# Rescheduling the next chunk's preparation in the compressed-interaction tower: PE job plan, sync DMA order, GpSimd order, and the first layer-1 products moved to VectorE

A Trainium2 kernel in raw Bass, reviewed for correctness before it was run.

## The reference

~~~python
import numpy as np
import jax
import jax.numpy as jnp
def _softmax(x, axis=-1):
    return jax.nn.softmax(x, axis=axis)
def _gelu(x):
    return jax.nn.gelu(x, approximate=True)
def _silu(x):
    return jax.nn.silu(x)
def _sigmoid(x):
    return jax.nn.sigmoid(x)
def _layernorm(x, axis=-1, eps=1e-05):
    m = jnp.mean(x, axis=axis, keepdims=True)
    v = jnp.var(x, axis=axis, keepdims=True)
    return (x - m) / jnp.sqrt(v + eps)
def _scatter_add(tgt, idx, src, axis=0):
    return tgt.at[idx].add(src)
def _segment_sum(src, seg, n):
    return jax.ops.segment_sum(src, seg, n)
kernel_name = 'mk_dlrm_tower_d1_rec_r8_58edbe'
def setup_inputs(seed: int=0):
    np.random.seed(seed)
    _w = jnp.asarray
    def _rec_inputs():
        import jax
        import jax.numpy as jnp
        _tk = jax.random.key(seed)
        dense_ctx = jax.random.normal(jax.random.fold_in(_tk, 190), (1024, 16), jnp.float32)
        ids = jnp.stack([jax.random.randint(jax.random.fold_in(_tk, 200 + f), (1024,), 0, v, jnp.int32) for f, v in enumerate([1000, 1000, 1000, 1250, 12500, 125000, 125000, 1250, 1000, 1250, 1250, 125000, 1000, 1000, 12500, 125000, 12500, 125000, 125000, 12500, 1250, 1000, 125000, 1000, 1000, 12500, 1250, 1000, 12500, 1000, 1000, 1000])], axis=1)
        tbl_0 = 0.05 * jax.random.normal(jax.random.fold_in(_tk, 500 + 0), (1000, 16), jnp.float32)
        tbl_1 = 0.05 * jax.random.normal(jax.random.fold_in(_tk, 500 + 1), (1000, 16), jnp.float32)
        tbl_2 = 0.05 * jax.random.normal(jax.random.fold_in(_tk, 500 + 2), (1000, 16), jnp.float32)
        tbl_3 = 0.05 * jax.random.normal(jax.random.fold_in(_tk, 500 + 3), (1250, 16), jnp.float32)
        tbl_4 = 0.05 * jax.random.normal(jax.random.fold_in(_tk, 500 + 4), (12500, 16), jnp.float32)
        tbl_5 = 0.05 * jax.random.normal(jax.random.fold_in(_tk, 500 + 5), (125000, 16), jnp.float32)
        tbl_6 = 0.05 * jax.random.normal(jax.random.fold_in(_tk, 500 + 6), (125000, 16), jnp.float32)
        tbl_7 = 0.05 * jax.random.normal(jax.random.fold_in(_tk, 500 + 7), (1250, 16), jnp.float32)
        tbl_8 = 0.05 * jax.random.normal(jax.random.fold_in(_tk, 500 + 8), (1000, 16), jnp.float32)
        tbl_9 = 0.05 * jax.random.normal(jax.random.fold_in(_tk, 500 + 9), (1250, 16), jnp.float32)
        tbl_10 = 0.05 * jax.random.normal(jax.random.fold_in(_tk, 500 + 10), (1250, 16), jnp.float32)
        tbl_11 = 0.05 * jax.random.normal(jax.random.fold_in(_tk, 500 + 11), (125000, 16), jnp.float32)
        tbl_12 = 0.05 * jax.random.normal(jax.random.fold_in(_tk, 500 + 12), (1000, 16), jnp.float32)
        tbl_13 = 0.05 * jax.random.normal(jax.random.fold_in(_tk, 500 + 13), (1000, 16), jnp.float32)
        tbl_14 = 0.05 * jax.random.normal(jax.random.fold_in(_tk, 500 + 14), (12500, 16), jnp.float32)
        tbl_15 = 0.05 * jax.random.normal(jax.random.fold_in(_tk, 500 + 15), (125000, 16), jnp.float32)
        tbl_16 = 0.05 * jax.random.normal(jax.random.fold_in(_tk, 500 + 16), (12500, 16), jnp.float32)
        tbl_17 = 0.05 * jax.random.normal(jax.random.fold_in(_tk, 500 + 17), (125000, 16), jnp.float32)
        tbl_18 = 0.05 * jax.random.normal(jax.random.fold_in(_tk, 500 + 18), (125000, 16), jnp.float32)
        tbl_19 = 0.05 * jax.random.normal(jax.random.fold_in(_tk, 500 + 19), (12500, 16), jnp.float32)
        tbl_20 = 0.05 * jax.random.normal(jax.random.fold_in(_tk, 500 + 20), (1250, 16), jnp.float32)
        tbl_21 = 0.05 * jax.random.normal(jax.random.fold_in(_tk, 500 + 21), (1000, 16), jnp.float32)
        tbl_22 = 0.05 * jax.random.normal(jax.random.fold_in(_tk, 500 + 22), (125000, 16), jnp.float32)
        tbl_23 = 0.05 * jax.random.normal(jax.random.fold_in(_tk, 500 + 23), (1000, 16), jnp.float32)
        tbl_24 = 0.05 * jax.random.normal(jax.random.fold_in(_tk, 500 + 24), (1000, 16), jnp.float32)
        tbl_25 = 0.05 * jax.random.normal(jax.random.fold_in(_tk, 500 + 25), (12500, 16), jnp.float32)
        tbl_26 = 0.05 * jax.random.normal(jax.random.fold_in(_tk, 500 + 26), (1250, 16), jnp.float32)
        tbl_27 = 0.05 * jax.random.normal(jax.random.fold_in(_tk, 500 + 27), (1000, 16), jnp.float32)
        tbl_28 = 0.05 * jax.random.normal(jax.random.fold_in(_tk, 500 + 28), (12500, 16), jnp.float32)
        tbl_29 = 0.05 * jax.random.normal(jax.random.fold_in(_tk, 500 + 29), (1000, 16), jnp.float32)
        tbl_30 = 0.05 * jax.random.normal(jax.random.fold_in(_tk, 500 + 30), (1000, 16), jnp.float32)
        tbl_31 = 0.05 * jax.random.normal(jax.random.fold_in(_tk, 500 + 31), (1000, 16), jnp.float32)
        _rk = jax.random.fold_in(_tk, 7)
        W_top1 = 0.0693375 * jax.random.normal(jax.random.fold_in(_tk, 801), (208, 512), jnp.float32)
        W_top2 = 0.0441942 * jax.random.normal(jax.random.fold_in(_tk, 802), (512, 256), jnp.float32)
        W_top3 = 0.0625 * jax.random.normal(jax.random.fold_in(_tk, 803), (256, 1), jnp.float32)
        b_top1 = jnp.zeros((512,), jnp.float32)
        b_top2 = jnp.zeros((256,), jnp.float32)
        return (dense_ctx, ids, tbl_0, tbl_1, tbl_2, tbl_3, tbl_4, tbl_5, tbl_6, tbl_7, tbl_8, tbl_9, tbl_10, tbl_11, tbl_12, tbl_13, tbl_14, tbl_15, tbl_16, tbl_17, tbl_18, tbl_19, tbl_20, tbl_21, tbl_22, tbl_23, tbl_24, tbl_25, tbl_26, tbl_27, tbl_28, tbl_29, tbl_30, tbl_31, W_top1, b_top1, W_top2, b_top2, W_top3)
    dense_ctx, ids, tbl_0, tbl_1, tbl_2, tbl_3, tbl_4, tbl_5, tbl_6, tbl_7, tbl_8, tbl_9, tbl_10, tbl_11, tbl_12, tbl_13, tbl_14, tbl_15, tbl_16, tbl_17, tbl_18, tbl_19, tbl_20, tbl_21, tbl_22, tbl_23, tbl_24, tbl_25, tbl_26, tbl_27, tbl_28, tbl_29, tbl_30, tbl_31, W_top1, b_top1, W_top2, b_top2, W_top3 = _rec_inputs()
    def _L0_rec_setup():
        import jax, jax.numpy as jnp
        import numpy as np
        B, M, D = (2048, 32, 16)
        LAYERS = [64, 64, 64]
        key = jax.random.key(seed)
        ks = jax.random.split(key, 4)
        inp = {'embeddings': jax.random.normal(ks[0], (B, M, D), dtype=jnp.float32)}
        hk_1 = M
        for i, hk in enumerate(LAYERS):
            scale = (2.0 / (M * hk_1 + hk)) ** 0.5
            inp[f'W{i}'] = jax.random.normal(ks[i + 1], (M, hk_1, hk), dtype=jnp.float32) * scale
            hk_1 = hk
        return inp
    _L0_rec_all = _L0_rec_setup()
    _L0_rec_in = {k: v for k, v in _L0_rec_all.items() if k in ('W0', 'W1', 'W2')}
    del _L0_rec_all
    return {'dense_ctx': dense_ctx, 'ids': ids, 'tbl_0': tbl_0, 'tbl_1': tbl_1, 'tbl_2': tbl_2, 'tbl_3': tbl_3, 'tbl_4': tbl_4, 'tbl_5': tbl_5, 'tbl_6': tbl_6, 'tbl_7': tbl_7, 'tbl_8': tbl_8, 'tbl_9': tbl_9, 'tbl_10': tbl_10, 'tbl_11': tbl_11, 'tbl_12': tbl_12, 'tbl_13': tbl_13, 'tbl_14': tbl_14, 'tbl_15': tbl_15, 'tbl_16': tbl_16, 'tbl_17': tbl_17, 'tbl_18': tbl_18, 'tbl_19': tbl_19, 'tbl_20': tbl_20, 'tbl_21': tbl_21, 'tbl_22': tbl_22, 'tbl_23': tbl_23, 'tbl_24': tbl_24, 'tbl_25': tbl_25, 'tbl_26': tbl_26, 'tbl_27': tbl_27, 'tbl_28': tbl_28, 'tbl_29': tbl_29, 'tbl_30': tbl_30, 'tbl_31': tbl_31, 'W_top1': W_top1, 'b_top1': b_top1, 'W_top2': W_top2, 'b_top2': b_top2, 'W_top3': W_top3, 'L0_rec_W0': _L0_rec_in['W0'], 'L0_rec_W1': _L0_rec_in['W1'], 'L0_rec_W2': _L0_rec_in['W2']}
def reference(dense_ctx, ids, tbl_0, tbl_1, tbl_2, tbl_3, tbl_4, tbl_5, tbl_6, tbl_7, tbl_8, tbl_9, tbl_10, tbl_11, tbl_12, tbl_13, tbl_14, tbl_15, tbl_16, tbl_17, tbl_18, tbl_19, tbl_20, tbl_21, tbl_22, tbl_23, tbl_24, tbl_25, tbl_26, tbl_27, tbl_28, tbl_29, tbl_30, tbl_31, W_top1, b_top1, W_top2, b_top2, W_top3, L0_rec_W0, L0_rec_W1, L0_rec_W2):
    import jax
    import jax.numpy as jnp
    def _L0_rec_ref(embeddings, W0, W1, W2):
        import jax, jax.numpy as jnp
        import numpy as np
        B, M, D = (2048, 32, 16)
        LAYERS = [64, 64, 64]
        x0 = embeddings
        xk = x0
        outs = []
        for W in (W0, W1, W2):
            xk = jax.nn.relu(jnp.einsum('bmd,bhd,mhk->bkd', x0, xk, W))
            outs.append(jnp.sum(xk, axis=2))
        return jnp.concatenate(outs, axis=1)
    e = jnp.stack([tbl_0[ids[:, 0]], tbl_1[ids[:, 1]], tbl_2[ids[:, 2]], tbl_3[ids[:, 3]], tbl_4[ids[:, 4]], tbl_5[ids[:, 5]], tbl_6[ids[:, 6]], tbl_7[ids[:, 7]], tbl_8[ids[:, 8]], tbl_9[ids[:, 9]], tbl_10[ids[:, 10]], tbl_11[ids[:, 11]], tbl_12[ids[:, 12]], tbl_13[ids[:, 13]], tbl_14[ids[:, 14]], tbl_15[ids[:, 15]], tbl_16[ids[:, 16]], tbl_17[ids[:, 17]], tbl_18[ids[:, 18]], tbl_19[ids[:, 19]], tbl_20[ids[:, 20]], tbl_21[ids[:, 21]], tbl_22[ids[:, 22]], tbl_23[ids[:, 23]], tbl_24[ids[:, 24]], tbl_25[ids[:, 25]], tbl_26[ids[:, 26]], tbl_27[ids[:, 27]], tbl_28[ids[:, 28]], tbl_29[ids[:, 29]], tbl_30[ids[:, 30]], tbl_31[ids[:, 31]]], axis=1)
    z = _L0_rec_ref(e, L0_rec_W0, L0_rec_W1, L0_rec_W2)
    z = z.reshape(z.shape[0], -1)
    h = jnp.concatenate([z, dense_ctx], axis=1)
    h = jnp.maximum(h @ W_top1 + b_top1, 0.0)
    h = jnp.maximum(h @ W_top2 + b_top2, 0.0)
    y = h @ W_top3
    return y
_drawn_inputs = setup_inputs
def setup_inputs(seed=0):
    import zlib
    import numpy as np
    out = dict(_drawn_inputs(seed))
    spreads = {'b_top1': (0.0, 2.0), 'b_top2': (0.0, 0.8)}
    factors = {'tbl_0': 8.0,
     'tbl_1': 8.0,
     'tbl_2': 8.0,
     'tbl_3': 8.0,
     'tbl_4': 8.0,
     'tbl_5': 8.0,
     'tbl_6': 8.0,
     'tbl_7': 8.0,
     'tbl_8': 8.0,
     'tbl_9': 8.0,
     'tbl_10': 8.0,
     'tbl_11': 8.0,
     'tbl_12': 8.0,
     'tbl_13': 8.0,
     'tbl_14': 8.0,
     'tbl_15': 8.0,
     'tbl_16': 8.0,
     'tbl_17': 8.0,
     'tbl_18': 8.0,
     'tbl_19': 8.0,
     'tbl_20': 8.0,
     'tbl_21': 8.0,
     'tbl_22': 8.0,
     'tbl_23': 8.0,
     'tbl_24': 8.0,
     'tbl_25': 8.0,
     'tbl_26': 8.0,
     'tbl_27': 8.0,
     'tbl_28': 8.0,
     'tbl_29': 8.0,
     'tbl_30': 8.0,
     'tbl_31': 8.0,
     'L0_rec_W0': 3.628,
     'L0_rec_W1': 8.0,
     'L0_rec_W2': 8.0,
     'dense_ctx': 7.79}
    for name, (base, spread) in spreads.items():
        noise = np.random.default_rng([zlib.crc32(name.encode()), seed]).standard_normal(out[name].shape)
        drawn = base * np.exp(spread * noise) if base else spread * noise
        out[name] = jnp.asarray(drawn.astype(out[name].dtype))
    for name, factor in factors.items():
        out[name] = (out[name] * factor).astype(out[name].dtype)
    return out
~~~

## The kernel before

This version passed the check below.

~~~python
import concourse.bass as bass
from concourse import mybir
from contextlib import ExitStack
B, M, D, K = 1024, 32, 16, 64
P = 128
CHUNKS = B // P
COLS = D * P
HALF = COLS // 2
BLK = HALF // 2
TILES = M * K // P
STEPS = TILES // 2
DMA_STEPS = (0, 2, 4, 6)
PE_STEPS = tuple(s for s in range(STEPS) if s not in DMA_STEPS)
SHIFTS = 4
L1_TILES = M // 2 // SHIFTS + 1
L1_LAST = M // 2
SLOTS = 4
H1, H2 = 512, 256
QUART = COLS // 4
LATE = 8
SPREADS = 4 * len(PE_STEPS)
def spread_times():
    times = []
    for j in range(SPREADS):
        s = PE_STEPS[j // 4]
        at = max([2 * s + 3] + [t + 1 for t in times[-1:]])
        assert at <= 16 + 2 * s - 2
        times.append(at)
    return times
TIMES = spread_times()
HEAD = sum(t < TILES for t in TIMES)
def head(q):
    return {TIMES[j]: [("spread", q, j)] for j in range(HEAD)}
def tail(q):
    return {TIMES[j] - TILES: [("spread", q, j)] for j in range(HEAD, SPREADS)}
def spread_at(j):
    return 2 * PE_STEPS[j // 4] + j % 4 // 2, j % 2
def with_next(at, extra):
    at = {k: list(v) for k, v in at.items()}
    for pos, job in extra:
        at.setdefault(pos, []).append(job)
    return at
AFTER = max([TIMES[j] - TILES for j in range(HEAD, SPREADS)], default=-1) + 1
PLAN = [tail(0),
        with_next(head(1), [(12, ("parts", 0)), (13, ("parts", 1)), (14, ("x0", 0)), (15, ("x0", 1))]),
        with_next(tail(1), [(AFTER, ("parts", 2)), (AFTER + 1, ("parts", 3)),
                            (AFTER + 2, ("x0", 2)), (AFTER + 3, ("x0", 3))]),
        head(0)]
PLAN_LAST = [tail(0), head(1), tail(1), {}]
def in_order(plan):
    return [job for at in plan for k in sorted(at) for job in at[k]]
JOBS = in_order(PLAN)
JOBS_LAST = in_order(PLAN_LAST)
JOBS_FIRST = [("parts", i) for i in range(4)] + [("x0", i) for i in range(4)] + \
             [("spread", 0, j) for j in range(HEAD)]
assert len(JOBS) % 2 == 0
def build(nc, ids, tables, dense_t, ident, select, w0a, w0b, w1, w2, wt1, bt1, wt2, bt2, wt3, out):
    fp32, bf16, i32 = mybir.dt.float32, mybir.dt.bfloat16, mybir.dt.int32
    ALU = mybir.AluOpType
    ACT = mybir.ActivationFunctionType
    with ExitStack() as ctx:
        def sb(name, shape, dt=fp32):
            return ctx.enter_context(nc.sbuf_tensor(name, shape, dt))
        def ps(name, shape):
            return ctx.enter_context(nc.psum_tensor(name, shape, fp32))
        def sem(name):
            return ctx.enter_context(nc.semaphore(name))
        scratch = nc.dram_tensor("x0_scratch", (CHUNKS, 2 * M, COLS), fp32, kind="Internal").ap()
        ids_all = sb("ids_all", [P, CHUNKS + 1, M], i32)
        idx = sb("idx", [P, M], i32)
        rows = sb("rows", [P, M * D])
        rest = sb("rest", [P, M * D])
        parts = sb("parts", [P, 3, M * D], bf16)
        x0rep = sb("x0rep", [P, COLS])
        x0parts = sb("x0parts", [3 * M, COLS], bf16)
        x0shift = sb("x0shift", [P, L1_TILES, HALF])
        spread = sb("spread", [P, TILES, HALF])
        prod = sb("prod", [P, SLOTS, 2, HALF])
        prod1 = sb("prod1", [P, L1_TILES, HALF])
        w_1 = sb("w_1", [P, L1_TILES, K])
        w_1b = sb("w_1b", [P, L1_TILES, K])
        w_2 = sb("w_2", [P, TILES, K])
        w_3 = sb("w_3", [P, TILES, K])
        identb = sb("identb", [P, P], bf16)
        sel = sb("sel", [3 * M, 2 * len(PE_STEPS) + 1, P], bf16)
        relu_out = [sb(f"relu_out{l}", [P, BLK]) for l in range(3)]
        half_sum = sb("half_sum", [P, 2 * P])
        pair_sum = sb("pair_sum", [P, 3, P])
        last_sum = sb("last_sum", [P, P])
        z = sb("z", [P, 3, B])
        b_1 = sb("b_1", [P, H1 // P])
        b_2 = sb("b_2", [P, H2 // P])
        w_top3 = sb("w_top3", [P, H2 // P])
        y = x0rep[0:1, 0:B]
        w_top1 = sb("w_top1", [P, 3, H1])
        w_topd = sb("w_topd", [D, H1])
        w_top2 = sb("w_top2", [P, H1 // P, H2])
        dense = sb("dense", [D, B])
        h_1 = [prod[:, 2 * i, :, :].rearrange("p a n -> p (a n)").rearrange("p (t n) -> p t n", n=BLK)
               for i in range(2)]
        h_2 = [prod[:, 2 * i + 1, 0, :].rearrange("p (t n) -> p t n", n=BLK) for i in range(2)]
        SEL = 2 * len(PE_STEPS)
        flat = prod[:, :, :, :].rearrange("p s a n -> p (s a n)")
        sel_f32 = flat[0:3 * M, 0:(SEL + 1) * P]
        identf = flat[:, (SEL + 1) * P:(SEL + 2) * P]
        acc = [ps(f"acc{i}", [P, BLK]) for i in range(2)]
        staged = [ps(f"staged{i}", [P, BLK]) for i in range(2)]
        x1 = ps("x1", [P, HALF])
        x2 = ps("x2", [P, HALF])
        ids_in = sem("ids_in")
        consts_in = sem("consts_in")
        w1_in = sem("w1_in")
        w23_in = sem("w23_in")
        small_in = sem("small_in")
        tower_in = sem("tower_in")
        ids_padded = sem("ids_padded")
        idx_set = sem("idx_set")
        gathered = sem("gathered")
        split = sem("split")
        cast_done = sem("cast_done")
        w1_zeroed = sem("w1_zeroed")
        w1_folded = sem("w1_folded")
        filled = sem("filled")
        emptied = sem("emptied")
        scratch_in = [sem(f"scratch_in{i}") for i in range(2)]
        shift_in = sem("shift_in")
        spread_in = {s: sem(f"spread_in{s}") for s in DMA_STEPS}
        prod1_ready = sem("prod1_ready")
        prod1_free = sem("prod1_free")
        prod_ready = sem("prod_ready")
        prod_free = sem("prod_free")
        x1_ready = sem("x1_ready")
        x2_ready = sem("x2_ready")
        relu_ready = [sem(f"relu_ready{l}") for l in range(3)]
        relu_free = [sem(f"relu_free{l}") for l in range(3)]
        summed = sem("summed")
        passed = sem("passed")
        h1_mm, h1_out, h2_mm, h2_out = sem("h1_mm"), sem("h1_out"), sem("h2_mm"), sem("h2_out")
        y_mm, y_out, stored = sem("y_mm"), sem("y_out"), sem("stored")
        def job_no(c, job, jobs=JOBS):
            return len(JOBS_FIRST) + len(JOBS) * c + jobs.index(job)
        def spread_done(c, q, s, jobs):
            j = 4 * PE_STEPS.index(s) + 3
            if q == 1 or j >= HEAD:
                return 2 + job_no(c, ("spread", q, j), jobs) + 1
            if isinstance(c, int) and c == 0:
                return 2 + JOBS_FIRST.index(("spread", 0, j)) + 1
            return 2 + job_no(c - 1, ("spread", 0, j)) + 1
        def x0parts_done(c, i):
            if isinstance(c, int) and c == 0:
                return 2 + JOBS_FIRST.index(("parts", i)) + 1
            return 2 + job_no(c - 1, ("parts", i)) + 1
        FIRST_SUMS, SUMS = 1, 9
        block = ctx.enter_context(nc.Block())
        @block.sync
        def _(sp):
            def held(semaphore, value):
                sp.wait_ge(semaphore, value)
                sp.sem_inc(passed, 1)
            sp.dma_start(ids_all[:, 0:CHUNKS, :], ids.rearrange("(c p) m -> p c m", p=P)).then_inc(ids_in, 16)
            sp.dma_start(identf, ident).then_inc(consts_in, 16)
            sp.dma_start(sel_f32.rearrange("p (t n) -> p t n", n=P),
                         select).then_inc(consts_in, 16)
            sp.dma_start(w_1[:, 0:4, :], w0a[:, 0:4, :]).then_inc(w1_in, 16)
            sp.dma_start(w_1[0:L1_LAST, 4, :], w0a[0:L1_LAST, 4, :]).then_inc(w1_in, 16)
            sp.wait_ge(w1_zeroed, 1)
            sp.dma_start(w_1b[M:P, 0, :], w0b[M:P, 0, :]).then_inc(w1_in, 16)
            sp.dma_start(w_1b[:, 1:4, :], w0b[:, 1:4, :]).then_inc(w1_in, 16)
            sp.dma_start(w_1b[0:L1_LAST, 4, :], w0b[0:L1_LAST, 4, :]).then_inc(w1_in, 16)
            for w_sb, w_dram in ((w_2, w1), (w_3, w2)):
                for a in range(2):
                    sp.dma_start(w_sb[K * a:K * a + K, :, :],
                                 w_dram.rearrange("(t a) h k -> a h t k", a=2)[a]).then_inc(w23_in, 16)
            sp.dma_start(b_1[:, :], bt1.rearrange("(t p) -> p t", p=P), allow_slow_non_contiguous=True).then_inc(small_in, 16)
            sp.dma_start(b_2[:, :], bt2.rearrange("(t p) -> p t", p=P), allow_slow_non_contiguous=True).then_inc(small_in, 16)
            sp.dma_start(w_top3[:, :], wt3.rearrange("(t p) o -> p (t o)", p=P), allow_slow_non_contiguous=True).then_inc(small_in, 16)
            def store_x0(c, q, done):
                held(emptied, done)
                sp.dma_start(scratch[c, :, q * HALF:(q + 1) * HALF],
                             x0rep[0:2 * M, q * HALF:(q + 1) * HALF]).then_inc(scratch_in[q], 16)
            def load_shifts(c, q, pair):
                held(scratch_in[q], 16 * (c + 1))
                if not (isinstance(pair, int) and pair == 0):
                    held(prod1_ready, L1_TILES * pair)
                for g in range(SHIFTS):
                    at = scratch[c, g, q * HALF:(q + 1) * HALF]
                    src = bass.AP(tensor=at.tensor, offset=at.offset,
                                  ap=[[COLS, M], [SHIFTS * COLS, 4], [1, HALF]])
                    sp.dma_start(x0shift[M * g:M * g + M, 0:4, :], src).then_inc(shift_in, 16)
                sp.dma_start(x0shift[0:L1_LAST, 4, :],
                             scratch[c, M // 2:M // 2 + L1_LAST, q * HALF:(q + 1) * HALF]).then_inc(shift_in, 16)
            def load_spread(c, q, first_step):
                held(scratch_in[q], 16 * (c + 1))
                for s in DMA_STEPS:
                    if first_step is not None:
                        held(prod_ready, first_step + s + 1)
                    for a in range(2):
                        at = scratch[c, 4 * s + a, q * HALF:(q + 1) * HALF]
                        src = bass.AP(tensor=at.tensor, offset=at.offset,
                                      ap=[[0, K], [2 * COLS, 2], [1, HALF]])
                        sp.dma_start(spread[K * a:K * a + K, 2 * s:2 * s + 2, :], src).then_inc(spread_in[s], 16)
            def load_tower():
                for a in range(2):
                    sp.dma_start(w_top1[K * a:K * a + K, :, :],
                                 wt1[0:3 * K, :].rearrange("(l p) n -> p l n", p=K)).then_inc(tower_in, 16)
                sp.dma_start(w_topd[:, :], wt1[3 * K:3 * K + D, :]).then_inc(tower_in, 16)
                sp.dma_start(w_top2[:, :, :], wt2.rearrange("(t p) n -> p t n", p=P)).then_inc(tower_in, 16)
                sp.dma_start(dense[:, :], dense_t).then_inc(tower_in, 16)
            store_x0(0, 0, 2 + 6)
            load_shifts(0, 0, 0)
            load_spread(0, 0, None)
            store_x0(0, 1, 2 + 8)
            load_shifts(0, 1, 1)
            load_tower()
            with sp.Fori(0, CHUNKS - 1) as c:
                load_spread(c, 1, 4 * STEPS * c + STEPS)
                store_x0(c + 1, 0, 2 + job_no(c, ("x0", 1)) + 1)
                load_shifts(c + 1, 0, 2 * c + 2)
                store_x0(c + 1, 1, 2 + job_no(c, ("x0", 3)) + 1)
                load_shifts(c + 1, 1, 2 * c + 3)
                load_spread(c + 1, 0, 4 * STEPS * c + 3 * STEPS)
            load_spread(CHUNKS - 1, 1, 4 * STEPS * (CHUNKS - 1) + STEPS)
            sp.wait_ge(y_out, 2)
            sp.dma_start(out.rearrange("b o -> o b"), y[:, :]).then_inc(stored, 16)
            sp.wait_ge(stored, 16)
        @block.gpsimd
        def _(pool):
            def held(semaphore, value):
                pool.wait_ge(semaphore, value)
                pool.sem_inc(passed, 1)
            def set_idx(c):
                nc.gpsimd.tensor_copy(idx[:, :], ids_all[:, c, :]).then_inc(idx_set, 1)
            def gather(fields):
                for m in fields:
                    nc.gpsimd.indirect_dma_start(
                        rows[:, m * D:(m + 1) * D], None, tables[m],
                        bass.IndirectOffsetOnAxis(ap=idx[:, m:m + 1], axis=0)).then_inc(gathered, 16)
            def split_rows(c, parts_read=0, first=False):
                held(gathered, 16 * M * (c + 1))
                if not first:
                    held(filled, parts_read)
                nc.gpsimd.tensor_copy(parts[:, 0, :], rows[:, :]).then_inc(split, 1)
                pool.wait_ge(split, 4 * c + 1)
                nc.gpsimd.tensor_tensor(rest[:, :], rows[:, :], parts[:, 0, :], ALU.subtract).then_inc(split, 1)
                held(split, 4 * c + 2)
                nc.gpsimd.tensor_copy(parts[:, 1, :], rest[:, :]).then_inc(split, 1)
                pool.wait_ge(split, 4 * c + 3)
                nc.gpsimd.tensor_tensor(parts[:, 2, :], rest[:, :], parts[:, 1, :], ALU.subtract).then_inc(split, 1)
            def layer_1(c, q, x0_done):
                pair = 2 * c + q
                pool.wait_ge(emptied, x0_done)
                pool.wait_ge(shift_in, 16 * (SHIFTS + 1) * (pair + 1))
                for j in range(L1_TILES):
                    n = P if j < L1_TILES - 1 else L1_LAST
                    pool.wait_ge(prod1_free, L1_TILES * pair + j + 1)
                    nc.gpsimd.tensor_tensor(prod1[0:n, j, :], x0rep[0:n, q * HALF:(q + 1) * HALF],
                                            x0shift[0:n, j, :], ALU.mult).then_inc(prod1_ready, 1)
            def sum_d(c, q, layer, so_far):
                r = relu_out[layer]
                pair = 2 * c + q
                pool.wait_ge(summed, so_far)
                pool.wait_ge(relu_ready[layer], pair + (2 if layer == 2 else 1))
                nc.gpsimd.tensor_tensor(half_sum[:, :], r[:, 0:2 * P], r[:, 2 * P:4 * P],
                                        ALU.add).then_inc(relu_free[layer], 1)
                pool.wait_ge(relu_free[layer], pair + 2)
                to = pair_sum[:, layer, :] if q == 0 else last_sum[:, :]
                nc.gpsimd.tensor_tensor(to, half_sum[:, 0:P], half_sum[:, P:2 * P], ALU.add).then_inc(summed, 1)
                if q == 1:
                    held(summed, so_far + 1)
                    nc.gpsimd.tensor_tensor(z[:, layer, bass.ts(c, P)], pair_sum[:, layer, :],
                                            last_sum[:, :], ALU.add).then_inc(summed, 1)
            pool.sem_inc(relu_free[0], 1)
            pool.sem_inc(relu_free[1], 1)
            pool.sem_inc(relu_free[2], 1)
            nc.gpsimd.memset(ids_all[:, CHUNKS, :], 0).then_inc(ids_padded, 1)
            pool.wait_ge(ids_padded, 1)
            pool.wait_ge(ids_in, 16)
            set_idx(0)
            pool.wait_ge(idx_set, 1)
            gather(range(M))
            split_rows(0, first=True)
            set_idx(1)
            pool.wait_ge(idx_set, 2)
            pool.wait_ge(split, 4)
            gather(range(M - LATE))
            layer_1(0, 0, 2 + 6)
            sum_d(0, 0, 0, 0)
            def chunk(c, last):
                sums = FIRST_SUMS + SUMS * c
                x0_done = 2 + 8 if isinstance(c, int) and c == 0 else \
                    2 + len(JOBS_FIRST) + len(JOBS) * (c - 1) + JOBS.index(("x0", 3)) + 1
                layer_1(c, 1, x0_done)
                if not last:
                    gather(range(M - LATE, M))
                    split_rows(c + 1, parts_read=len(JOBS_FIRST) + len(JOBS) * c)
                sum_d(c, 0, 1, sums)
                sum_d(c, 1, 0, sums + 1)
                if not last:
                    layer_1(c + 1, 0, 2 + job_no(c, ("x0", 1)) + 1)
                sum_d(c, 0, 2, sums + 3)
                if not last:
                    set_idx(c + 2)
                    held(idx_set, c + 3)
                    held(split, 4 * (c + 2))
                    gather(range(M - LATE))
                sum_d(c, 1, 1, sums + 4)
                if not last:
                    sum_d(c + 1, 0, 0, sums + 6)
                    sum_d(c, 1, 2, sums + 7)
                else:
                    sum_d(c, 1, 2, sums + 6)
            with pool.Fori(0, CHUNKS - 1) as c:
                chunk(c, False)
            chunk(CHUNKS - 1, True)
            pool.wait_ge(gathered, 16 * (M * CHUNKS + M - LATE))
        @block.vector
        def _(dve):
            nc.vector.memset(w_1b[0:M, 0, :], 0.0).then_inc(w1_zeroed, 1)
            dve.wait_ge(consts_in, 32)
            nc.vector.tensor_copy(identb[:, :], identf).then_inc(cast_done, 1)
            nc.vector.tensor_copy(sel[:, :, :].rearrange("p t n -> p (t n)"), sel_f32).then_inc(cast_done, 1)
            dve.wait_ge(w1_in, 80)
            dve.wait_ge(w1_zeroed, 1)
            nc.vector.tensor_tensor(w_1[:, 0:4, :], w_1[:, 0:4, :], w_1b[:, 0:4, :], ALU.add).then_inc(w1_folded, 1)
            nc.vector.tensor_tensor(w_1[0:L1_LAST, 4, :], w_1[0:L1_LAST, 4, :], w_1b[0:L1_LAST, 4, :],
                                    ALU.add).then_inc(w1_folded, 1)
            dve.wait_ge(cast_done, 2)
            def products(n, s, x):
                dve.wait_ge(prod_free, n + 1)
                nc.vector.tensor_tensor(prod[:, s % SLOTS, :, :], spread[:, 2 * s:2 * s + 2, :],
                                        x[:, :].rearrange("p (a n) -> p a n", a=1).to_broadcast([P, 2, HALF]),
                                        ALU.mult).then_inc(prod_ready, 1)
            def chunk(c, jobs):
                for q in range(2):
                    n = 4 * STEPS * c + 2 * STEPS * q
                    dve.wait_ge(x1_ready, 2 * c + q + 1)
                    for s in range(STEPS):
                        if s in DMA_STEPS:
                            dve.wait_ge(spread_in[s], 32 * (2 * c + q + 1))
                        else:
                            dve.wait_ge(emptied, spread_done(c, q, s, jobs))
                        products(n + s, s, x1)
                    dve.wait_ge(x2_ready, 2 * c + q + 1)
                    for s in range(STEPS):
                        products(n + STEPS + s, s, x2)
            with dve.Fori(0, CHUNKS - 1) as c:
                chunk(c, JOBS)
            chunk(CHUNKS - 1, JOBS_LAST)
        @block.scalar
        def _(act):
            act.sem_inc(emptied, 2)
            act.sem_inc(relu_ready[2], 1)
            def empty(n, bank, job):
                src = staged[bank % 2]
                act.wait_ge(filled, n + 1)
                if job[0] == "spread":
                    t, blk = spread_at(job[2])
                    nc.scalar.activation(spread[:, t, blk * BLK:(blk + 1) * BLK], src[:, :],
                                         ACT.Copy).then_inc(emptied, 1)
                elif job[0] == "x0":
                    i = job[1]
                    nc.scalar.activation(x0rep[:, i * QUART:(i + 1) * QUART], src[:, :],
                                         ACT.Copy).then_inc(emptied, 1)
                else:
                    i = job[1]
                    nc.scalar.activation(x0parts[:, i * QUART:(i + 1) * QUART],
                                         src[0:3 * M, 0:QUART // 2].bitcast(bf16), ACT.Copy).then_inc(emptied, 1)
            def twice(bank, to, ready, layer, pair):
                for blk in range(2):
                    for half in range(2):
                        last = nc.scalar.activation(to[K * half:K * half + K, blk * BLK:(blk + 1) * BLK],
                                                    acc[bank][K * blk:K * blk + K, :], ACT.Relu)
                last.then_inc(ready, 1)
                once(bank, layer, pair)
            def once(bank, layer, pair):
                act.wait_ge(relu_free[layer], pair + 1)
                nc.scalar.activation(relu_out[layer][:, :], acc[bank][:, :], ACT.Relu).then_inc(relu_ready[layer], 1)
            def contracted(c, stage):
                act.wait_ge(prod_free, SLOTS + 4 * STEPS * c + STEPS * (stage + 1))
            def contracted_1(pair):
                act.wait_ge(prod1_free, L1_TILES * (pair + 2))
            for n, job in enumerate(JOBS_FIRST):
                empty(n, n, job)
            contracted_1(0)
            twice(1, x1, x1_ready, 0, 0)
            def chunk(c, plan, last):
                base, k = len(JOBS_FIRST) + len(JOBS) * c, 0
                def stage_jobs(at):
                    nonlocal k
                    for pos in sorted(at):
                        for job in at[pos]:
                            if job in (("x0", 0), ("x0", 2)):
                                q = job[1] // 2
                                act.wait_ge(prod1_ready, L1_TILES * (2 * c + q + 1))
                                act.wait_ge(scratch_in[q], 16 * (c + 1))
                            empty(base + k, len(JOBS_FIRST) + k, job)
                            k += 1
                stage_jobs(plan[0])
                contracted(c, 0)
                twice(0, x2, x2_ready, 1, 2 * c)
                contracted_1(2 * c + 1)
                twice(1, x1, x1_ready, 0, 2 * c + 1)
                stage_jobs(plan[1])
                contracted(c, 1)
                once(0, 2, 2 * c)
                stage_jobs(plan[2])
                contracted(c, 2)
                twice(1, x2, x2_ready, 1, 2 * c + 1)
                if not last:
                    contracted_1(2 * c + 2)
                    twice(0, x1, x1_ready, 0, 2 * c + 2)
                stage_jobs(plan[3])
                contracted(c, 3)
                once(0 if last else 1, 2, 2 * c + 1)
            with act.Fori(0, CHUNKS - 1) as c:
                chunk(c, PLAN, False)
            chunk(CHUNKS - 1, PLAN_LAST, True)
            act.wait_ge(small_in, 48)
            for i in range(2):
                act.wait_ge(h1_mm, i + 1)
                for t in range(H1 // P):
                    last = nc.scalar.activation(h_1[i][:, t, :], (x1, x2)[t // 2][:, (t % 2) * BLK:(t % 2 + 1) * BLK],
                                                ACT.Relu, bias=b_1[:, t:t + 1])
                last.then_inc(h1_out, 1)
                act.wait_ge(h2_mm, i + 1)
                for t in range(H2 // P):
                    last = nc.scalar.activation(h_2[i][:, t, :], acc[t][:, :], ACT.Relu, bias=b_2[:, t:t + 1])
                last.then_inc(h2_out, 1)
                act.wait_ge(y_mm, i + 1)
                nc.scalar.activation(y[:, i * BLK:(i + 1) * BLK], staged[i][0:1, :], ACT.Copy).then_inc(y_out, 1)
        @block.tensor
        def _(pe):
            pe.sem_inc(prod1_free, L1_TILES)
            pe.sem_inc(prod_free, SLOTS)
            def job_matmuls(c, n, bank, job):
                to = staged[bank % 2]
                if job == ("parts", 0):
                    pe.wait_ge(split, 4 * (c + 1))
                if job[0] == "x0":
                    pe.wait_ge(emptied, x0parts_done(c, job[1]))
                pe.wait_ge(emptied, n + 1)
                if job[0] == "spread":
                    _, q, j = job
                    col = q * HALF + (j % 2) * BLK
                    nc.tensor.matmul(to[:, :], sel[:, j // 2, :], x0parts[:, col:col + BLK],
                                     start=True, stop=True).then_inc(filled, 1)
                elif job[0] == "x0":
                    nc.tensor.matmul(to[:, :], sel[:, SEL, :], x0parts[:, job[1] * QUART:(job[1] + 1) * QUART],
                                     start=True, stop=True).then_inc(filled, 1)
                else:
                    for i in range(4):
                        d = 4 * job[1] + i
                        src = parts[:, 0, d:d + 1]
                        three = bass.AP(tensor=src.tensor, offset=src.offset,
                                        ap=[list(src.ap[0]), [D, 3 * M]])
                        last = nc.tensor.transpose(to[0:3 * M, i * P // 2:(i + 1) * P // 2].bitcast(bf16), three,
                                                   identb[:, :])
                    last.then_inc(filled, 1)
            def contract(bank, w, moving, start, stop):
                for blk in range(2):
                    last = nc.tensor.matmul(acc[bank][K * blk:K * blk + K, :], w,
                                            moving[:, blk * BLK:(blk + 1) * BLK], start=start, stop=stop)
                return last
            def layer_1(c, q, bank):
                for j in range(L1_TILES):
                    n = P if j < L1_TILES - 1 else L1_LAST
                    pe.wait_ge(prod1_ready, L1_TILES * (2 * c + q) + j + 1)
                    contract(bank, w_1[0:n, j, :], prod1[0:n, j, :], j == 0,
                             j == L1_TILES - 1).then_inc(prod1_free, 1)
            def layer(c, n, bank, w, at, base, k):
                for i in range(TILES):
                    if i % 2 == 0:
                        pe.wait_ge(prod_ready, n + i // 2 + 1)
                    last = contract(bank, w[:, i, :], prod[:, i // 2 % SLOTS, i % 2, :], i == 0, i == TILES - 1)
                    if i % 2 == 1:
                        last.then_inc(prod_free, 1)
                    for job in at.get(i, ()):
                        job_matmuls(c + 1, base + k, len(JOBS_FIRST) + k, job)
                        k += 1
                return k
            pe.wait_ge(consts_in, 32)
            pe.wait_ge(cast_done, 2)
            for n, job in enumerate(JOBS_FIRST):
                job_matmuls(0, n, n, job)
            pe.wait_ge(w1_folded, 2)
            layer_1(0, 0, 1)
            pe.wait_ge(w23_in, 64)
            def chunk(c, plan, last):
                base = len(JOBS_FIRST) + len(JOBS) * c
                n = 4 * STEPS * c
                pe.wait_ge(relu_ready[0], 2 * c + 1)
                k = layer(c, n, 0, w_2, plan[0], base, 0)
                pe.wait_ge(relu_ready[2], 2 * c + 1)
                layer_1(c, 1, 1)
                pe.wait_ge(relu_ready[1], 2 * c + 1)
                k = layer(c, n + STEPS, 0, w_3, plan[1], base, k)
                pe.wait_ge(relu_ready[0], 2 * c + 2)
                k = layer(c, n + 2 * STEPS, 1, w_2, plan[2], base, k)
                pe.wait_ge(relu_ready[2], 2 * c + 2)
                if not last:
                    layer_1(c + 1, 0, 0)
                    pe.wait_ge(emptied, x0parts_done(c + 1, 3))
                    pe.wait_ge(relu_ready[1], 2 * c + 2)
                layer(c, n + 3 * STEPS, 0 if last else 1, w_3, plan[3], base, k)
            with pe.Fori(0, CHUNKS - 1) as c:
                chunk(c, PLAN, False)
            chunk(CHUNKS - 1, PLAN_LAST, True)
            pe.wait_ge(tower_in, 80)
            pe.wait_ge(small_in, 48)
            pe.wait_ge(summed, FIRST_SUMS + SUMS * CHUNKS - 1)
            for i in range(2):
                if i:
                    pe.wait_ge(h1_out, i)
                cols = slice(i * BLK, (i + 1) * BLK)
                for t in range(H1 // P):
                    to = (x1, x2)[t // 2][:, (t % 2) * BLK:(t % 2 + 1) * BLK]
                    for l in range(3):
                        nc.tensor.matmul(to, w_top1[:, l, t * P:(t + 1) * P], z[:, l, cols],
                                         start=l == 0, stop=False)
                    last = nc.tensor.matmul(to, w_topd[:, t * P:(t + 1) * P], dense[:, cols], start=False, stop=True)
                last.then_inc(h1_mm, 1)
                pe.wait_ge(h1_out, i + 1)
                if i:
                    pe.wait_ge(h2_out, i)
                for t in range(H2 // P):
                    for s in range(H1 // P):
                        last = nc.tensor.matmul(acc[t][:, :], w_top2[:, s, t * P:(t + 1) * P], h_1[i][:, s, :],
                                                start=s == 0, stop=s == H1 // P - 1)
                last.then_inc(h2_mm, 1)
                pe.wait_ge(h2_out, i + 1)
                for s in range(H2 // P):
                    last = nc.tensor.matmul(staged[i][0:1, :], w_top3[:, s:s + 1], h_2[i][:, s, :],
                                            start=s == 0, stop=s == H2 // P - 1)
                last.then_inc(y_mm, 1)
def kernel(**inputs):
    import numpy as np
    import concourse.bacc as bacc
    from concourse.bass_utils import run_bass_kernel_spmd
    nc = bacc.Bacc("TRN2", target_bir_lowering=False, num_devices=1)
    arrays = {}
    def give(name, a):
        arrays[name] = np.ascontiguousarray(a)
        return nc.dram_tensor(name, arrays[name].shape, mybir.dt.from_np(arrays[name].dtype),
                              kind="ExternalInput").ap()
    w0 = np.asarray(inputs["L0_rec_W0"])
    g, m, j = np.meshgrid(np.arange(SHIFTS), np.arange(M), np.arange(L1_TILES), indexing="ij")
    h = (m + SHIFTS * j + g) % M
    tiles = [2 * s + a for s in PE_STEPS for a in range(2)]
    select = np.zeros((3, M, len(tiles) + 1, 2, K), np.float32)
    for i, t in enumerate(tiles):
        for a in range(2):
            select[:, 2 * t + a, i, a, :] = 1.0
    select[:, :, -1] = np.tile(np.eye(M, dtype=np.float32), (1, P // M)).reshape(M, 2, K)
    args = [give("ids", inputs["ids"]),
            [give(f"tbl_{i}", inputs[f"tbl_{i}"]) for i in range(M)],
            give("dense_t", np.asarray(inputs["dense_ctx"]).T),
            give("ident", np.eye(P, dtype=np.float32)),
            give("select", select.reshape(3 * M, len(tiles) + 1, P)),
            give("w0a", w0[m, h].reshape(P, L1_TILES, K)),
            give("w0b", w0[h, m].reshape(P, L1_TILES, K)),
            give("w1", inputs["L0_rec_W1"]), give("w2", inputs["L0_rec_W2"]),
            give("wt1", inputs["W_top1"]), give("bt1", inputs["b_top1"]),
            give("wt2", inputs["W_top2"]), give("bt2", inputs["b_top2"]),
            give("wt3", inputs["W_top3"])]
    out = nc.dram_tensor("y_out_dram", (B, 1), mybir.dt.float32, kind="ExternalOutput").ap()
    build(nc, *args, out)
    r = run_bass_kernel_spmd(nc, [arrays], core_ids=[0])
    return r.results[0]["y_out_dram"]
~~~

## The change

The change starts the next chunk's x0 preparation earlier. Its first two transposes and replications move from the end of the second contraction stage to positions 5 to 8. The sync queue then stores that half and loads its shifts between the early and late spread loads. GpSimd sets indices sooner, and issues the following gathers in two groups. VectorE takes over the very first set of layer-1 products, which it can compute while it has nothing else to do.

~~~diff
--- before.py
+++ after.py
@@ -9,16 +9,18 @@
 BLK = HALF // 2
 TILES = M * K // P
 STEPS = TILES // 2
 DMA_STEPS = (0, 2, 4, 6)
+EARLY_STEPS = tuple(s for s in DMA_STEPS if s < 4)
+LATE_STEPS = tuple(s for s in DMA_STEPS if s >= 4)
 PE_STEPS = tuple(s for s in range(STEPS) if s not in DMA_STEPS)
 SHIFTS = 4
 L1_TILES = M // 2 // SHIFTS + 1
 L1_LAST = M // 2
 SLOTS = 4
 H1, H2 = 512, 256
 QUART = COLS // 4
-LATE = 8
+SOON, LATE = 12, 8
 SPREADS = 4 * len(PE_STEPS)
 def spread_times():
     times = []
     for j in range(SPREADS):
@@ -41,9 +43,9 @@
         at.setdefault(pos, []).append(job)
     return at
 AFTER = max([TIMES[j] - TILES for j in range(HEAD, SPREADS)], default=-1) + 1
 PLAN = [tail(0),
-        with_next(head(1), [(12, ("parts", 0)), (13, ("parts", 1)), (14, ("x0", 0)), (15, ("x0", 1))]),
+        with_next(head(1), [(5, ("parts", 0)), (6, ("parts", 1)), (7, ("x0", 0)), (8, ("x0", 1))]),
         with_next(tail(1), [(AFTER, ("parts", 2)), (AFTER + 1, ("parts", 3)),
                             (AFTER + 2, ("x0", 2)), (AFTER + 3, ("x0", 3))]),
         head(0)]
 PLAN_LAST = [tail(0), head(1), tail(1), {}]
@@ -188,11 +190,11 @@
                                   ap=[[COLS, M], [SHIFTS * COLS, 4], [1, HALF]])
                     sp.dma_start(x0shift[M * g:M * g + M, 0:4, :], src).then_inc(shift_in, 16)
                 sp.dma_start(x0shift[0:L1_LAST, 4, :],
                              scratch[c, M // 2:M // 2 + L1_LAST, q * HALF:(q + 1) * HALF]).then_inc(shift_in, 16)
-            def load_spread(c, q, first_step):
+            def load_spread(c, q, steps, first_step):
                 held(scratch_in[q], 16 * (c + 1))
-                for s in DMA_STEPS:
+                for s in steps:
                     if first_step is not None:
                         held(prod_ready, first_step + s + 1)
                     for a in range(2):
                         at = scratch[c, 4 * s + a, q * HALF:(q + 1) * HALF]
@@ -207,20 +209,21 @@
                 sp.dma_start(w_top2[:, :, :], wt2.rearrange("(t p) n -> p t n", p=P)).then_inc(tower_in, 16)
                 sp.dma_start(dense[:, :], dense_t).then_inc(tower_in, 16)
             store_x0(0, 0, 2 + 6)
             load_shifts(0, 0, 0)
-            load_spread(0, 0, None)
+            load_spread(0, 0, DMA_STEPS, None)
             store_x0(0, 1, 2 + 8)
             load_shifts(0, 1, 1)
             load_tower()
             with sp.Fori(0, CHUNKS - 1) as c:
-                load_spread(c, 1, 4 * STEPS * c + STEPS)
+                load_spread(c, 1, EARLY_STEPS, 4 * STEPS * c + STEPS)
                 store_x0(c + 1, 0, 2 + job_no(c, ("x0", 1)) + 1)
                 load_shifts(c + 1, 0, 2 * c + 2)
+                load_spread(c, 1, LATE_STEPS, 4 * STEPS * c + STEPS)
                 store_x0(c + 1, 1, 2 + job_no(c, ("x0", 3)) + 1)
                 load_shifts(c + 1, 1, 2 * c + 3)
-                load_spread(c + 1, 0, 4 * STEPS * c + 3 * STEPS)
-            load_spread(CHUNKS - 1, 1, 4 * STEPS * (CHUNKS - 1) + STEPS)
+                load_spread(c + 1, 0, DMA_STEPS, 4 * STEPS * c + 3 * STEPS)
+            load_spread(CHUNKS - 1, 1, DMA_STEPS, 4 * STEPS * (CHUNKS - 1) + STEPS)
             sp.wait_ge(y_out, 2)
             sp.dma_start(out.rearrange("b o -> o b"), y[:, :]).then_inc(stored, 16)
             sp.wait_ge(stored, 16)
         @block.gpsimd
@@ -282,28 +285,29 @@
             set_idx(1)
             pool.wait_ge(idx_set, 2)
             pool.wait_ge(split, 4)
             gather(range(M - LATE))
-            layer_1(0, 0, 2 + 6)
             sum_d(0, 0, 0, 0)
             def chunk(c, last):
                 sums = FIRST_SUMS + SUMS * c
                 x0_done = 2 + 8 if isinstance(c, int) and c == 0 else \
                     2 + len(JOBS_FIRST) + len(JOBS) * (c - 1) + JOBS.index(("x0", 3)) + 1
                 layer_1(c, 1, x0_done)
                 if not last:
                     gather(range(M - LATE, M))
+                sum_d(c, 0, 1, sums)
+                if not last:
                     split_rows(c + 1, parts_read=len(JOBS_FIRST) + len(JOBS) * c)
-                sum_d(c, 0, 1, sums)
-                sum_d(c, 1, 0, sums + 1)
-                if not last:
-                    layer_1(c + 1, 0, 2 + job_no(c, ("x0", 1)) + 1)
-                sum_d(c, 0, 2, sums + 3)
-                if not last:
                     set_idx(c + 2)
                     held(idx_set, c + 3)
                     held(split, 4 * (c + 2))
-                    gather(range(M - LATE))
+                sum_d(c, 1, 0, sums + 1)
+                if not last:
+                    gather(range(SOON))
+                    layer_1(c + 1, 0, 2 + job_no(c, ("x0", 1)) + 1)
+                sum_d(c, 0, 2, sums + 3)
+                if not last:
+                    gather(range(SOON, M - LATE))
                 sum_d(c, 1, 1, sums + 4)
                 if not last:
                     sum_d(c + 1, 0, 0, sums + 6)
                     sum_d(c, 1, 2, sums + 7)
@@ -329,8 +333,14 @@
                 dve.wait_ge(prod_free, n + 1)
                 nc.vector.tensor_tensor(prod[:, s % SLOTS, :, :], spread[:, 2 * s:2 * s + 2, :],
                                         x[:, :].rearrange("p (a n) -> p a n", a=1).to_broadcast([P, 2, HALF]),
                                         ALU.mult).then_inc(prod_ready, 1)
+            dve.wait_ge(emptied, 2 + 6)
+            dve.wait_ge(shift_in, 16 * (SHIFTS + 1))
+            for j in range(L1_TILES):
+                n = P if j < L1_TILES - 1 else L1_LAST
+                nc.vector.tensor_tensor(prod1[0:n, j, :], x0rep[0:n, 0:HALF], x0shift[0:n, j, :],
+                                        ALU.mult).then_inc(prod1_ready, 1)
             def chunk(c, jobs):
                 for q in range(2):
                     n = 4 * STEPS * c + 2 * STEPS * q
                     dve.wait_ge(x1_ready, 2 * c + q + 1)
~~~

## The check

The check is the build for the chip, then a run in the instruction-level simulator with its race detector on. The run must end, and the outputs must be finite and agree with the reference within bounds. The ways it can end:

A. it passes
B. a data race: two accesses to the same memory (SBUF, PSUM or DRAM) that nothing orders, a PSUM bank conflict among them
C. a semaphore race: a wait that different increments can meet, or an increment or clear that is not ordered with a wait and can change what the wait sees
D. deadlock or hang: instructions wait on each other for ever, whether the build finds the cycle, the simulator stops, or the run times out
E. NaN or inf turns up in an output or on the way
F. wrong values: finite, but they differ from the reference by more than the check allows
G. a read of memory that was never written or still holds another tile's data, or an access out of bounds
H. the build refuses the kernel: no space, an operand or instruction that the hardware rules do not allow, or a check of the builder such as low-precision accumulation
I. the chip stops the program with an error

## The review, before the run

**Job numbering.** `TIMES` is 5..20, `HEAD` is 11 and `AFTER` is 5. `JOBS` stays at 40 entries (5+15+9+11) and `JOBS_FIRST` at 19.
- In `JOBS`, parts 0 and 1 are now 6 and 8, x0 0 and 1 are 10 and 12, and spread(1,3) is 11. Parts 2 and 3 and x0 2 and 3 stay at 25 to 28.
- PE and ACT walk the same plan, so the `staged` parity agrees. In the loop, the waits that name a job derive from `JOBS.index`. With a dynamic c=0, `x0_done` gives 2+19-40+28+1 = 10, as needed.

**x0parts.** Moved parts 0 and 1 overwrite columns 0..1023. Their last readers, spread(0,11..15), are in `PLAN[0]`, and in-order `filled` proves them done. The interleaved spread(1,·) jobs read columns 1024 and up, rewritten only in `PLAN[2]` after spread(1,15). The x0 0 job waits for `emptied` 40c+28, exactly parts 0.

**x0rep.** ACT still waits `prod1_ready >= 5(2c+q+1)` and `scratch_in[q] >= 16(c+1)` before overwriting. For c=0, q=0, the five increments now come from VectorE after its reads. Safe.

**prod1_ready with two producers.** This deserves the least trust.
- VectorE gives increments 1 to 5. Its inputs are covered by `emptied` at 8 (parts 0-3, x0 0-1) and `shift_in` at 80 (five DMAs).
- GpSimd's first increment comes after `sum_d(0, 0, 0, 0)`, which waits `relu_ready[0]`. ACT raises that after `contracted_1(0)`, i.e. `prod1_free >= 10`, so after PE consumed all five tiles.
- The producers therefore cannot interleave, and GpSimd's writes follow VectorE's.
- Sync's `load_shifts(0, 1, 1)` holds on `prod1_ready` 5, so `x0shift` is not replaced under VectorE.

**GpSimd rows, idx, parts.**
- `split_rows(c+1)` waits for 16·32·(c+2) on `gathered`, exactly the number issued by then. The 12+12 new gathers come after it.
- `set_idx(c + 2)` follows that wait, so no gather still reads `idx`.
- `held(split, 4 * (c + 2))` precedes both new gather groups, so `rows` is free.
- Final count: 56+7·32 = 280 gathers, and the closing wait is 16·(256+24).
- `parts` is guarded by `filled >= 19+40c`.

**summed.** The `sum_d` order is unchanged: offsets 0,1,3,4,6,7 with increments 1,2,1,2,1,2 total 9.

**Spread loads.** Each s still gets two DMAs, 32 per half, behind the same `prod_ready` threshold. The LATE group still reads `scratch[c]`; the intervening store writes `scratch[c+1]`. `scratch_in[1]` has not advanced in between.

**Deadlock.**
- PE at stage 1 position 5 waits for `split` 4(c+2). GpSimd needs layer_1(c,1), the late gathers and `sum_d(c,0,1)`. The last needs `relu_ready[1]` from the end of stage 0. None needs stage 1.
- Sync's store of half 0 needs x0 1 at stage 1 position 8, and the shift load needs `prod1_ready` 5(2c+2). Both are reachable before the LATE loads.
- VectorE stage 2 step 4 needs the LATE loads. These need only `prod_ready` 32c+13 and 32c+15, from stage 1.
- The half-1 store needs x0 3 at stage 2 position 8, after step 4, and sync queues it after the LATE loads. No cycle.
- GpSimd's layer_1(c+1,0) needs x0 1 and that shift load. Its preceding `sum_d(c,1,0)` needs `relu_ready[0]` 2c+2, which ACT raises before the stage 1 jobs.
- VectorE's new prologue waits need `cast_done`, `split` and sync's first store, none of which depends on later VectorE work.

**Operands and numerics.** The moved multiply is the same fp32 product, with both SBUF inputs starting at partition 0, so the Trainium skill's VectorE quadrant hazard (VectorE: DVE Perf Modes) is absent. No new buffer or PSUM bank is used, and the last tile keeps its 16 partitions on writer and reader.

Chances: A 89%, B 3%, C 3%, D 3%, E 0.3%, F 0.7%, G 0.3%, H 0.5%, I 0.2%.

Forecast: A

## The result

The version passed the check.

## Which parts matter

Each of these was run through the same check:

- the change without its part at lines 302 to 333 (from `set_idx(c + 2)`) of the kernel before: deadlocked ("DeadlockException: Deadlock detected! / simulate(): machine quiescent with 47 timeline(s) still parked — deadlock: /   core 0 I-1241: parked on SemWait { wait: SyncWait { sync_type: semaphore, id: 123, ant_name: Some("prod1_free"), wait_mode: sem_ge_imm, wait_value: Some(10), wait_reg: None }, receive_overhead_ns: 8 }")

## Why

The version passed. One run with a part left out deadlocked. That run bears on the hand-over of the first layer-1 products; the other points below rest on reading.

**The first products.** The change removes `layer_1(0, 0, 2 + 6)` from GpSimd and gives VectorE a prologue that makes the same five tiles.
- The left-out part drops that prologue and also keeps the old `set_idx(c + 2)` block, while the GpSimd call stays removed.
- ACT, after the `JOBS_FIRST` jobs, sits at `contracted_1(0)`. This waits `prod1_free` for `L1_TILES * (pair + 2)` = 10, the value in the tool text. PE's `sem_inc` supplies only 5.
- PE, after its own `JOBS_FIRST` jobs, sits at `layer_1(0, 0, 1)` and waits for `prod1_ready` 1.
- The first code left that raises `prod1_ready` is GpSimd's `layer_1(c, 1, x0_done)`. It comes after `sum_d(0, 0, 0, 0)`, which waits for `relu_ready[0]`.
- ACT raises `relu_ready[0]` only after `contracted_1(0)`. So ACT waits for PE, PE for GpSimd and GpSimd for ACT.

The message names the semaphore and value, not the engine. ACT is read from the immediate 10. GpSimd could meet 10 only inside its loop, which lies behind the stuck `sum_d`.

**Two producers of one count.** VectorE gives `prod1_ready` 1 to 5 after `dve.wait_ge(emptied, 2 + 6)` and `dve.wait_ge(shift_in, 16 * (SHIFTS + 1))`. GpSimd's first increment follows `sum_d(0, 0, 0, 0)`, hence PE's consumption of all five tiles. Sync's `held(prod1_ready, L1_TILES * pair)`, with pair 1, keeps `x0shift` until VectorE has read it.

**Moved plan jobs.** In `JOBS`, parts 0 is at 6 and x0 0 at 10. x0 0 waits `emptied` for 2+19+40c+6+1 = 28+40c, which is parts 0 done. The half of `x0parts` that parts 0 and 1 overwrite is last read by the spread jobs of `PLAN[0]`. `x0rep` is guarded by ACT's waits on `prod1_ready` and `scratch_in`. The job numbers come from `jobs.index`, so they moved with the plan.

**GpSimd order.** `held(gathered, 16 * M * (c + 1))`, called with c+1, matches the 32(c+2) gathers issued by then, so `set_idx(c + 2)` overwrites an idle `idx`. `held(split, 4 * (c + 2))` precedes `gather(range(SOON))`, so `rows` is free. Placing `split_rows` after `sum_d(c, 0, 2)` would hang: that sum waits for `relu_ready[2]` from the end of stage 1, while PE waits for the split at stage 1 position 5 (not run).

**Sync order.** The LATE loads for steps 4 and 6 wait on `prod_ready` 32c+13 and 32c+15, both from stage 1. They sit after the half-0 store and shifts, which need stage 1 position 8 and GpSimd's `layer_1(c, 1, ...)`. Put after the half-1 store, they would close a cycle. That store needs x0 3, which PE issues after stage 2 position 8. Position 8 needs product step 4, and VectorE waits for that step on `spread_in[4]` (not run).

**Not settled.** The plan move, the sync split and the GpSimd reordering were not left out separately. No run shows which waits have slack or whether the schedule is faster. The left-out run joins two edits, and it stops before the later `set_idx` block is reached.

## On a chip

No run above shows the new order's time on a chip, or whether overlapping GpSimd and VectorE work gains anything there. VectorE's five prologue products take two SBUF inputs, and the Trainium skill's page SBUF — State Buffer says such VectorE instructions contend with GpSimd instructions that read SBUF, so any overlap there may be smaller than the order suggests. The products inside VectorE's loop take one operand from PSUM (`x1` or `x2`), so this contention does not apply to them.

## The review in hindsight

The forecast was right. The deciding step was the treatment of `prod1_ready`. The review named it as the place deserving least trust and closed it with "The producers therefore cannot interleave, and GpSimd's writes follow VectorE's", taken from the chain through `relu_ready[0]` and `prod1_free` 10.

The left-out run stops at that same value of `prod1_free`. The chain that keeps the producers apart also makes VectorE's prologue indispensable, because GpSimd's next products lie behind the sum that depends on the first ones. The review used the chain for the race and did not spell out that second consequence, which it did not need for the forecast.

Its other sections put numbers on the job indices, the gather count of 280 and the placement of the LATE loads between the two stores. Rechecked against the printed code, these hold.

## What to carry to other kernels

When work moves from one engine to another, find the first increment of its semaphore on the new engine and check that it does not sit behind a wait that needs that work. In the run with the new producer missing, the only other producer stood behind such a wait and the kernel deadlocked. When a count gets a second producer and waits on it ask for less than the total, as with `prod1_ready`, name what orders the two producers' increments (here the wait that keeps GpSimd's first increment after VectorE's last), and check that the wait on the buffer's reuse still covers the new reader.
